# A change to a kernel

A Trainium2 kernel in raw Bass. Each change is traced through the code before it is run; then its result is given, and at the end why.

## The inputs

From the reference program:

~~~python
kernel_name = 'mk_xattn_ffn_d1_seqx_r4_acd5a2'
~~~

The reference program's inputs, by name, type and shape:

~~~text
x: float32 [16, 256, 256]
ctx_1024: float32 [16, 256, 256]
L0_xattn_Wq: float32 [256, 256]
L0_xattn_Wk: float32 [256, 256]
L0_xattn_Wv: float32 [256, 256]
L0_xattn_Wo: float32 [256, 256]
L0_ffn_gate_w: float32 [2, 256]
L0_ffn_w1: float32 [2, 256, 1024]
L0_ffn_b1: float32 [2, 1024]
L0_ffn_w2: float32 [2, 1024, 256]
L0_ffn_b2: float32 [2, 256]
L0_ffn_sw1: float32 [256, 1024]
L0_ffn_sb1: float32 [1024]
L0_ffn_sw2: float32 [1024, 256]
L0_ffn_sb2: float32 [256]
~~~

## The kernel

This version passes the check below. Parts that the changes do not touch are left out, as marked.

~~~python
from contextlib import ExitStack
import concourse.bass as bass
from concourse import mybir
ALU = mybir.AluOpType
ACT = mybir.ActivationFunctionType
AX_X = mybir.AxisListType.X
F32 = mybir.dt.float32
F32R = mybir.dt.float32r
BF16 = mybir.dt.bfloat16
I32 = mybir.dt.int32
P = 128
BATCH, SEQ, D = 16, 256, 256
HEADS, HD = 16, 16
PAIRS = HEADS // 2
BLOCK = 64
NBLK = SEQ // BLOCK
HIDDEN = 1024
EXPERTS = 3
DC = D // P
TT = SEQ // P
HT = HIDDEN // P
UNITS = HT // 2
CHUNK = 2 * P
TILE = TT * P
YCOLS = D + 4
QUEUE = BATCH * SEQ + TILE
QROWS = 2 * QUEUE
SKIPPED = 1 << 20
FIRST_LEFT, SECOND_LEFT = BATCH, BATCH + 1
PLACE_STEPS, CHOOSE_STEPS = 5, 7
EPS = 1e-5
QSCALE = HD ** -0.5
HROW = 64
SLOTS3 = 3 * HD
ROWS = SLOTS3 + 2 * NBLK
DOUBLES = PAIRS * TT // 2
VISITS = DOUBLES // 2
S_JOBS = [("s", j) for j in range(2 * DOUBLES) if j // 2 % 2 == 0]
ST_JOBS = [("st", j) for j in range(HEADS)]
NEXT_JOBS = [("xT", 0), ("k", 0), ("q", 0), ("v", 0)]
OTHERS = ([("mT", 0), ("xT", 0), ("k", 0), ("xr", 0), ("q", 0)] + ST_JOBS
          + [("at", 0), ("wo", 0), ("v", 0), ("x2T", 0)])
FILLED = {0: ("up", 1), 2: ("down", 0), 4: ("up", 2), 6: ("down", 1)}
CYCLE = S_JOBS[:2] + [("rk", 0)] + S_JOBS[2:] + OTHERS
EARLY_GUESSED, GUESSED = (1, 3, 5, 7), (2, 3, 7)
WORK_BANKS = 3
BANK = {job: job[1] % 2 for job in S_JOBS}
BANK |= {job: (n + WORK_BANKS - 1) % WORK_BANKS for n, job in enumerate(OTHERS)}
BANK["rk", 0] = WORK_BANKS - 1
EVACUATED = {
    "s": ("max_done", PAIRS * TT), "mT": ("m_lo", 1),
    "xT": ("xT_lo", 1), "k": ("k_lo", 1), "q": ("q_lo", 1), "v": ("v_copied", 1),
    "st": ("exp_done", HEADS), "at": ("at_lo", 1), "wo": ("x1_done", 1),
    "x2T": ("x2_lo", 1), "xr": ("xr_lo", 1), "rk": ("ranked", 1),
}
PROJ_ORDER = (1, 0, 2, 3)
W1_PIECES = EXPERTS * DC * HIDDEN // 512
W2_PIECES = EXPERTS * HT // 2
EARLY_PIECES = 4
STAGES, LATE_STAGES = 7, 3
SLOTS = [n % STAGES for n in range(2 * STAGES)]
SLOTS += [n % LATE_STAGES for n in range(W1_PIECES + W2_PIECES - len(SLOTS))]
SEMS = (
    "ident_loaded indicator_loaded consts_loaded proj_loaded0 proj_loaded1 proj_loaded2 proj_loaded3 "
    "stage_loaded0 stage_loaded1 stage_loaded2 stage_loaded3 stage_loaded4 stage_loaded5 stage_loaded6 "
    "x_loaded res_loaded ctx_loaded first_q_bounced first_k_bounced q_bounced k_bounced "
    "q_spread0 q_spread1 k_spread0 k_spread1 m_bounced shift_spread w1_stored "
    "w1_loaded0 w1_loaded1 w1_loaded2 w1_loaded3 w1_again0 w1_again1 w1_again2 w1_again3 bias_loaded tile_x_loaded tile_y_loaded "
    "x_queued y_queued padded out_done "
    "xT_full q_full k_full v_full s_full mT_full st_full pv_done at_full wo_full x2T_full xr_full rk_full "
    "hid_full w2_done table_full "
    "proj_hi xT_hi q_hi k_hi c_hi v_copied mT_hi exp_done log_done guessed at_hi x2_hi xr_hi relu_done stage_hi table_relu "
    "table_hi level_hi "
    "bias_summed consts_made consts_read proj_lo stage_lo_dve ln1_step ln1_done ln2_step ln2_done xT_lo q_lo k_lo "
    "max_done m_lo inverted checked t_done at_lo x1_done gate_step masked ranked x2_lo xr_lo y_done r_done "
    "level_sum level_made ids_moved "
    "zeroed stage_lo_pool veps1_done veps2_done rstd1_done rstd2_done c_lo hl_done table_lo "
    "place_step placed left_made pad_made"
).split()
def R(ap):
    return ap.bitcast(F32R)
def flat(ap):
    return ap.rearrange("p a b -> p (a b)")
def xattn_ffn(nc, x, ctxT, wT, w1, w2, b1, b2, gate_w, ident, indicator, blocksum, headsum, places, out):
    with ExitStack() as ctx:
        def sb(name, shape, dt=F32):
            return ctx.enter_context(nc.sbuf_tensor(name, shape, dt))
        def ps(name, shape):
            return ctx.enter_context(nc.psum_tensor(name, shape, F32))
        sem = {name: ctx.enter_context(nc.semaphore(name)) for name in SEMS}
        wp_hi, wp_lo = sb("wp_hi", [P, 4, DC, D]), sb("wp_lo", [P, 4, DC, D])
        W1 = sb("W1", [P, EXPERTS, UNITS, 2, DC, CHUNK])
        w2_hi, w2_lo = sb("w2_hi", [P, EXPERTS * HT, D]), sb("w2_lo", [P, EXPERTS * HT, D])
        id32 = sb("id32", [P, P])
        before16, ones16 = sb("before16", [P, P], BF16), sb("ones16", [P, P], BF16)
        bias1 = sb("bias1", [P, EXPERTS * HT])
        bias2 = sb("bias2", [P, D])
        gate = sb("gate", [P, 2, D])
        bsum, hsum = sb("bsum", [P, 32]), sb("hsum", [P, NBLK, 32])
        xin, x1 = sb("xin", [P, TT, D]), sb("x1", [P, TT, D])
        xhat1, xhat2 = sb("xhat1", [P, TT, D]), sb("xhat2", [P, TT, D])
        yp = sb("yp", [P, TT, YCOLS])
        guess, check = sb("guess", [P, SEQ]), sb("check", [P, SEQ])
        xt, yt = sb("xt", [P, TT, D]), sb("yt", [P, TT, YCOLS])
        ctx_in = sb("ctx_in", [P, DC, SEQ])
        c_hi, c_lo = sb("c_hi_t", [P, DC, SEQ]), sb("c_lo_t", [P, DC, SEQ])
        a_hi, a_lo = sb("a_hi_t", [P, DC, SEQ]), sb("a_lo_t", [P, DC, SEQ])
        T = sb("T", [P, PAIRS, SEQ])
        qn = T[:, 0:4, :].rearrange("p (part c) t -> p part c t", part=2)
        kn = T[:, 4:8, :].rearrange("p (part c) t -> p part c t", part=2)
        QP, KP = sb("QP", [P, PAIRS, SEQ]), sb("KP", [P, PAIRS, SEQ])
        V = sb("V", [P, TT, HEADS, 32])
        PT = sb("PT", [P, 4, TT, SEQ])
        nmax = sb("nmax", [P, TT, HEADS * NBLK])
        mT = sb("mT", [P, 2, P])
        Xs, Xr = sb("Xs", [P, 2, DC, SEQ]), sb("Xr", [P, 2, DC, SEQ])
        level, level_row = sb("level", [P, 2, D]), sb("level_row", [P, P])
        bsel = sb("bsel", [P, HT])
        h32, hh, hl = (sb(n, [P, 2, 2, SEQ]) for n in ("h32", "hh", "hl"))
        stats, mv, rstd = sb("stats", [P, 2, TT, 6]), sb("mv", [P, 2, TT, 2]), sb("rstd", [P, 2, TT])
        veps, eps, power = sb("veps", [P, 2, TT]), sb("eps", [P, TT]), sb("power", [P, TT])
        pause, idle = sb("pause", [1, 1]), sb("idle", [1, 8])
        gsc, mask = sb("gsc", [P, 2, TT]), sb("mask", [P, TT], BF16)
        ids, rank, own, gap = (sb(n, [P, TT]) for n in ("ids", "rank", "own", "gap"))
        pos = sb("pos", [P, TT], I32)
        count, next0, next1 = sb("count", [P, 1]), sb("next0", [P, 1]), sb("next1", [P, 1])
        which, ahead, taken = sb("which", [P, 1]), sb("ahead", [P, 1]), sb("taken", [P, 1])
        chosen = sb("chosen", [P, 4], I32)
        left = sb("left", [P, 4], I32)
        work = ps("work", [P, WORK_BANKS, 512])
        nd = ps("nd", [P, 2, 2, SEQ])
        hid, acc = ps("hid", [P, 2, 2, SEQ]), ps("acc", [P, TT, D])
        scratch_q = nc.dram_tensor("scratch_q", [2, D, SEQ], F32, kind="Internal").ap()
        scratch_k = nc.dram_tensor("scratch_k", [2, D, SEQ], F32, kind="Internal").ap()
        scratch_m = nc.dram_tensor("scratch_m", [2, HEADS * NBLK, SEQ], F32, kind="Internal").ap()
        shift_rows = scratch_m.rearrange("h (b s p) t -> s (h b) p t", s=2, b=NBLK)
        xq = nc.dram_tensor("xq", [QROWS, D], F32, kind="Internal").ap()
        yq = nc.dram_tensor("yq", [QROWS, YCOLS], F32, kind="Internal").ap()
        w1q = nc.dram_tensor("w1q", [2, UNITS, P, 2 * DC * CHUNK], F32, kind="Internal").ap()
        out_rows = out.rearrange("n t d -> (n t) d")
        def w1_piece(n):
            e, c, half = n // 4, n // 2 % 2, n % 2
            us = slice(2 * half, 2 * half + 2)
            return (w1[:, e, c, 512 * half:512 * half + 512].rearrange("p (a b) -> p a b", a=2),
                    W1[:, e, us, 0, c, :], W1[:, e, us, 1, c, :])
        def w2_piece(n):
            return tuple(w[:, 2 * n:2 * n + 2, :] for w in (w2, w2_hi, w2_lo))
        pieces = [w1_piece(n) for n in range(4)] + [w2_piece(n) for n in range(4)]
        pieces += [w1_piece(n) for n in range(4, W1_PIECES)] + [w2_piece(n) for n in range(4, W2_PIECES)]
        def stage(n, like):
            s = (h32[:, 0], h32[:, 1], yp[:, :, :], *(PT[:, k] for k in range(4)))[SLOTS[n]]
            return flat(s)[:, 0:512].rearrange("p (a b) -> p a b", a=2)
        def loaded(n):
            return sem[f"stage_loaded{SLOTS[n]}"], 16 * SLOTS[:n + 1].count(SLOTS[n])
        def by_vector(n):
            return n % 2 == 1 and n < 2 * STAGES
        def low_done(n):
            return (sem["stage_lo_dve" if by_vector(n) else "stage_lo_pool"],
                    sum(by_vector(m) == by_vector(n) for m in range(n + 1)))
        def slot_pieces(k):
            return range(EARLY_PIECES + 2 * (k - 1), EARLY_PIECES + 2 * k)
        def guessed(i):
            return EARLY_GUESSED if type(i) is int and i < 3 else GUESSED
        def guess_count(i, p):
            done = guessed(i).index(p) + 1
            if type(i) is int and i < 3:
                return len(EARLY_GUESSED) * i + done
            return len(GUESSED) * i + 3 * (len(EARLY_GUESSED) - len(GUESSED)) + done
        def inverses(i, p):
            done = p + 1 - sum(q <= p for q in guessed(i))
            if type(i) is int and i < 3:
                return (PAIRS - len(EARLY_GUESSED)) * i + done
            return (PAIRS - len(GUESSED)) * i + done - 3 * (len(EARLY_GUESSED) - len(GUESSED))
        def shared_unit(n, u):
            if type(n) is int and n == BATCH - 1:
                return tile_unit(BATCH - 2, u) + UNITS
            return UNITS * n + u if type(n) is int and n < 2 else 2 * UNITS * (n - 1) + u
        def tile_unit(m, u):
            if type(m) is int and m >= BATCH - 1:
                return tile_unit(BATCH - 3, u) + UNITS * (m - BATCH + 4)
            if type(m) is int and m == BATCH - 2:
                return tile_unit(BATCH - 3, u) + UNITS
            return 2 * UNITS * m + UNITS + u
        block = ctx.enter_context(nc.Block())
        def spread_q(engine, half):
            for slot, part in enumerate((0, 1, 0)):
                src = scratch_q[part].rearrange("(p s d) t -> s d p t", s=2, d=HD)
                for s in range(2):
                    r, ps = HROW * s + HD * slot, slice(4 * half, 4 * half + 4)
                    engine.dma_start(QP[r:r + HD, ps, :], src[s][:, ps]).then_inc(sem[f"q_spread{half}"], 16)
        @block.sync
        def _(sp):
            def load_x(n, first=False):
                if not first:
                    sp.wait_ge(sem["ln1_done"], n)
                sp.dma_start(xin[:, :, :], x[n].rearrange("(t p) d -> p t d", p=P)).then_inc(sem["x_loaded"], 16)
            def load_residual(n, first=False):
                if not first:
                    sp.wait_ge(sem["y_done"], n)
                sp.dma_start(x1[:, :, :], x[n].rearrange("(t p) d -> p t d", p=P)).then_inc(sem["res_loaded"], 16)
            def load_ctx(n, first=False):
                if not first:
                    sp.wait_ge(sem["c_lo"], n)
                sp.dma_start(ctx_in[:, :, :], ctxT[n].rearrange("(c p) t -> p c t", p=P)) \
                    .then_inc(sem["ctx_loaded"], 16)
            def bounce(n, part_done, parts, scratch, done):
                sp.wait_ge(sem[part_done], n + 1)
                sp.dma_start(scratch.rearrange("h (c p) t -> p h c t", p=P), parts).then_inc(sem[done], 16)
            def spread_k(half):
                for slot, part in enumerate((0, 0, 1)):
                    src = scratch_k[part].rearrange("(p s d) t -> s d p t", s=2, d=HD)
                    for s in range(2):
                        r, ps = HROW * s + HD * slot, slice(4 * half, 4 * half + 4)
                        sp.dma_start(KP[r:r + HD, ps, :], src[s][:, ps]).then_inc(sem[f"k_spread{half}"], 16)
            def spread(half):
                spread_k(half)
                spread_q(sp, half)
            def bounces(n):
                bounce(n, "k_lo", kn, scratch_k, "k_bounced")
                bounce(n, "q_lo", qn, scratch_q, "q_bounced")
# ... lines 221 to 231 left out
            def store_w1(e):
                for n in range(8 + 4 * e, 12 + 4 * e):
                    sp.wait_ge(*low_done(n))
                sp.dma_start(w1q[e].rearrange("u p k -> p u k"), W1[:, 1 + e].rearrange("p u h c k -> p u (h c k)")) \
                    .then_inc(sem["w1_stored"], 16)
            def load_w1(dst, expert, u, done="w1_loaded"):
                sp.dma_start(dst[:, u].rearrange("p h c k -> p (h c k)"), w1q[bass.ds(expert, 1), u]
                             .rearrange("o p k -> (o p) k")).then_inc(sem[f"{done}{u}"], 16)
            def load_tile_x(n, row):
                sp.dma_start(xt[:, :, :], xq[bass.ds(row, TILE), :].rearrange("(t p) d -> p t d", p=P)) \
                    .then_inc(sem["tile_x_loaded"], 16)
            def load_tile_y(m, row):
                if type(m) is not int or m > 1:
                    sp.wait_ge(sem["out_done"], 32 * (m - 1))
                sp.dma_start(yt[:, :, :], yq[bass.ds(row, TILE), :].rearrange("(t p) d -> p t d", p=P)) \
                    .then_inc(sem["tile_y_loaded"], 16)
# ... lines 248 to 294 left out
            def load_projection(n):
                w = PROJ_ORDER[n]
                sp.dma_start(PT[:, w], wT[w]).then_inc(sem[f"proj_loaded{n}"], 16)
# ... lines 298 to 359 left out
        def _(pe):
# ... lines 361 to 372 left out
            def split_product(dst, stat, mov):
                steps = [(s, m) for c in range(len(stat)) for s, m in
                         ((stat[c][0], mov[c][0]), (stat[c][0], mov[c][1]), (stat[c][1], mov[c][0]))]
                for n, (s, m) in enumerate(steps):
                    mm = nc.tensor.matmul(dst, R(s), R(m), start=n == 0, stop=n == len(steps) - 1)
                return mm
            def transposes(bank, src, done):
                for c in range(DC):
                    for t in range(TT):
                        mm = nc.tensor.transpose(bank[:, SEQ * c + P * t:SEQ * c + P * t + P],
                                                 src[:, t, P * c:P * c + P], id32[:, :])
                mm.then_inc(sem[done], 1)
            def front_xT(n, bank=None):
                bank = claim(n - 1, ("xT", 0)) if bank is None else bank
                pe.wait_ge(sem["ln1_done"], n + 1)
                transposes(bank, xhat1, "xT_full")
            def front_project(n, name, w, src_hi, src_lo, ready, bank=None, tile=True):
                bank = claim(n - 1, (name, 0), tile=tile) if bank is None else bank
                pe.wait_ge(sem[ready], n + 1)
                for o in range(DC):
                    cols = slice(P * o, P * o + P)
                    mm = split_product(bank[:, SEQ * o:SEQ * o + SEQ],
                                       [(wp_hi[:, w, c, cols], wp_lo[:, w, c, cols]) for c in range(DC)],
                                       [(src_hi[:, c, :], src_lo[:, c, :]) for c in range(DC)])
                mm.then_inc(sem[f"{name}_full"], 1)
            def front_v(n, bank=None):
                bank = claim(n - 1, ("v", 0)) if bank is None else bank
                for t in range(TT):
                    rows = slice(P * t, P * t + P)
                    mm = split_product(bank[:, D * t:D * t + D],
                                       [(c_hi[:, c, rows], c_lo[:, c, rows]) for c in range(DC)],
                                       [(wp_hi[:, 2, c, :], wp_lo[:, 2, c, :]) for c in range(DC)])
                mm.then_inc(sem["v_full"], 1)
            def scores(i, d, more=True):
                if d % 2 == 0:
                    banks = [claim(i, ("s", 2 * d + s)) for s in range(2)]
                else:
                    banks = [flat(nd[:, s]) for s in range(2)]
                    if d > 1:
                        pe.wait_ge(sem["max_done"], 2 * (DOUBLES * i + d - 1))
                    elif type(i) is not int or i > 0:
                        pe.wait_ge(sem["t_done"], PAIRS * i)
                if d in (0, 2):
                    pe.wait_ge(sem[f"q_spread{d // 2}"], 96 * i + 96)
                    pe.wait_ge(sem[f"k_spread{d // 2}"], 96 * i + 96)
                t, g = d // (PAIRS // 2), d % (PAIRS // 2)
                for n in range(2):
                    for s in range(2):
                        rows = slice(HROW * s, HROW * s + SLOTS3)
                        mm = nc.tensor.matmul(banks[s][:, SEQ * n:SEQ * n + SEQ],
                                              R(QP[rows, 2 * g + n, P * t:P * t + P]), R(KP[rows, 2 * g + n, :]),
                                              start=True, stop=True)
                        if n == 1:
                            mm.then_inc(sem["s_full"], 1)
            def visit(i, v):
                scores(i, 2 * v)
                scores(i, 2 * v + 1)
            def maxima(i):
                bank = claim(i, ("mT", 0))
                pe.wait_ge(sem["max_done"], 2 * DOUBLES * (i + 1))
                nc.tensor.transpose(bank[:, 0:P], nmax[:, :, :].rearrange("q t r -> q (t r)"), id32[:, :]) \
                    .then_inc(sem["mT_full"], 1)
            def scores_t(i, p, more):
# ... lines 436 to 438 left out
                for t in range(TT):
                    for s in range(2):
                        rows = slice(HROW * s, HROW * s + ROWS)
                        mm = nc.tensor.matmul(banks[s][:, SEQ * t:SEQ * t + SEQ], R(KP[rows, p, P * t:P * t + P]),
                                              R(QP[rows, p, :]), start=True, stop=True)
                        if t == TT - 1:
                            mm.then_inc(sem["st_full"], 1)
            def values(i, p):
                if p == 0:
                    pe.wait_ge(sem["v_copied"], i + 1)
                if p >= 2:
                    pe.wait_ge(sem["t_done"], PAIRS * i + p - 1)
                pe.wait_ge(sem["exp_done"], HEADS * i + 2 * p + 2)
                for kind in range(2):
                    for s in range(2):
                        for t in range(TT):
                            r = 32 * (2 * s + t)
                            mm = nc.tensor.matmul(nd[r:r + 32, p % 2, kind, :],
                                                  V[:, t, 2 * p + s, :] if kind == 0 else bsum[:, :],
                                                  PT[:, (2 * p + s) % 4, t, :], start=True, stop=True)
                mm.then_inc(sem["pv_done"], 1)
            def attention_out(i, more):
                bank = claim(i, ("at", 0), more).rearrange("p (c t) -> p c t", c=DC)
                pe.wait_ge(sem["t_done"], PAIRS * (i + 1))
                pairs = T[:, :, :].rearrange("p (c q) t -> p q c t", c=DC)
                for r in range(NBLK):
# ... lines 465 to 482 left out
            def prep_tokens(i, more):
                bank = claim(i, ("x2T", 0), more)
                pe.wait_ge(sem["ln2_done"], i + 1)
                transposes(bank, xhat2, "x2T_full")
            def tile_tokens(n, bank):
                pe.wait_ge(sem["tile_x_loaded"], 16 * n)
                transposes(bank, xt, "xr_full")
            def ranks(n, bank):
                pe.wait_ge(sem["masked"], n + 1)
                nc.tensor.matmul(bank[:, 0:TT], before16[:, :], mask[:, :], start=True, stop=False,
                                 skip_group_check=True)
                nc.tensor.matmul(bank[:, 1:3], ones16[:, :], mask[:, 0:1].to_broadcast([P, 2]), start=False,
                                 stop=False, skip_group_check=True)
                nc.tensor.matmul(bank[:, 2:3], ones16[:, :], mask[:, 1:2], start=False, stop=True,
                                 skip_group_check=True).then_inc(sem["rk_full"], 1)
            def up(g, u, weights, tokens):
                if type(g) is not int or g >= 2:
                    pe.wait_ge(sem["relu_done"], 2 * (g - 1))
                for a in range(2):
                    cols = slice(P * a, P * a + P)
                    mm = split_product(hid[:, u % 2, a, :],
                                       [(weights[:, u, 0, c, cols], weights[:, u, 1, c, cols]) for c in range(DC)],
                                       [(tokens[:, 0, c, :], tokens[:, 1, c, :]) for c in range(DC)])
                mm.then_inc(sem["hid_full"], 1)
# ... lines 507 to 519 left out
            def shared_up(n, u):
                if u == 0:
                    pe.wait_ge(sem["x2_lo"], n + 1)
                up(shared_unit(n, u), u, W1[:, 0], Xs)
# ... lines 524 to 534 left out
            def tile_up(m, u, weights=W1[:, 1], tokens=Xr):
                if u == 0:
                    pe.wait_ge(sem["xr_lo"], m)
                if type(m) is not int or m < FIRST_LEFT:
                    pe.wait_ge(sem[f"w1_loaded{u}"], 16 * m)
                elif m == FIRST_LEFT:
                    pe.wait_ge(sem[f"w1_again{u}"], 16)
                up(tile_unit(m, u), u, weights, tokens)
# ... lines 543 to 563 left out
            def fill(n, m, tile, p, expert):
                if tile:
                    way, u = FILLED.get(p, (None, 0))
                    if way == "up":
                        tile_up(m, u)
                    elif way == "down":
                        tile_down(m, u, expert)
                elif n >= 0 and p in (1, 3):
                    shared_down(n, 2 + p // 2)
            def iteration(i, shared, tile, more):
# ... lines 574 to 611 left out
                scores_t(i, 0, more)
                for p in range(PAIRS):
                    fill(n, m, tile, p, expert)
                    if p + 1 < PAIRS:
                        scores_t(i, p + 1, more)
                    values(i, p)
# ... lines 618 to 637 left out
            pe.wait_ge(sem["proj_lo"], 1)
            front_project(0, "k", 1, c_hi, c_lo, "c_lo", flat(nd[:, 1]))
            pe.wait_ge(sem["proj_lo"], 2)
            front_project(0, "q", 0, a_hi, a_lo, "xT_lo", flat(nd[:, 0]))
            pe.wait_ge(sem["proj_lo"], 3)
            front_v(0, flat(acc))
            pe.wait_ge(sem["consts_made"], 1)
            for name in ("xT_lo", "q_lo", "k_lo", "v_copied"):
                pe.wait_ge(sem[name], 1)
            iteration(0, False, False, True)
            pe.wait_ge(*low_done(2 * STAGES - 1))
            pe.wait_ge(*low_done(len(pieces) - 1))
            iteration(1, True, False, True)
            iteration(2, True, False, True)
            iteration(3, True, True, True)
            with pe.Fori(4, BATCH - 1) as i:
                iteration(i, True, True, True)
            iteration(BATCH - 1, True, True, False)
            last = BATCH - 1
            pe.wait_ge(sem["x2_lo"], BATCH)
            ranks(last, work[:, 2, :])
            expert = pe.value_load(chosen[0:1, 1:2], min_val=0, max_val=1)
            tile_down(last - 1, 0, expert)
            tile_up(last - 1, 2)
            tile_down(last - 1, 1, expert)
            tile_up(last - 1, 3)
            tile_down(last - 1, 2, expert)
            shared_up(last, 0)
            tile_down(last - 1, 3, expert)
            shared_up(last, 1)
            shared_down(last, 0)
            shared_up(last, 2)
            shared_down(last, 1)
            shared_up(last, 3)
            tile_tokens(last, work[:, 0, :])
            shared_down(last, 2)
            tile_up(last, 0)
            shared_down(last, 3)
            tile_up(last, 1)
            expert = pe.value_load(chosen[0:1, 3:4], min_val=0, max_val=1)
            tiles = ((last, W1[:, 1], Xr), (FIRST_LEFT, W1[:, 0], Xs), (SECOND_LEFT, W1[:, 2], Xr))
            for (m, weights, tokens), after in zip(tiles, tiles[1:] + (None,)):
                tile_down(m, 0, expert)
                tile_up(m, 2, weights, tokens)
                tile_down(m, 1, expert)
                tile_up(m, 3, weights, tokens)
                if after:
                    tile_tokens(after[0], work[:, (after[0] - last) % 2, :])
                tile_down(m, 2, expert)
                if after:
                    tile_up(after[0], 0, after[1], after[2])
                tile_down(m, 3, expert)
                if after:
                    tile_up(after[0], 1, after[1], after[2])
                    expert = after[0] - FIRST_LEFT
        @block.scalar
        def _(act):
            def high(i, full, src, dst, done, scale=1.0):
                act.wait_ge(sem[full], i + 1)
                nc.scalar.activation(R(dst), src, ACT.Copy, scale=scale).then_inc(sem[done], 1)
            def work_bank(name, shape="p (c t) -> p c t"):
                return work[:, BANK[(name, 0)], :].rearrange(shape, c=2)
            def front_x(n, src_x=None):
                high(n, "xT_full", work_bank("xT") if src_x is None else src_x, a_hi[:, :, :], "xT_hi")
            def front_k(n, src=None):
                high(n, "k_full", work_bank("k") if src is None else src, kn[:, 0], "k_hi")
            def front_q(n, src=None):
                high(n, "q_full", work_bank("q") if src is None else src, qn[:, 0], "q_hi", QSCALE)
            def front_v(n, src_v=None):
                src_v = work_bank("v") if src_v is None else src_v
                act.wait_ge(sem["v_full"], n + 1)
                for b in range(2):
                    rows = slice(BLOCK * b, BLOCK * b + BLOCK)
                    last = nc.scalar.activation(V[rows, :, :, HD * b:HD * b + HD],
                                                src_v[rows].rearrange("p t (h d) -> p t h d", h=HEADS), ACT.Copy)
                last.then_inc(sem["v_copied"], 1)
            def context_high(n):
                act.wait_ge(sem["ctx_loaded"], 16 * n + 16)
                if type(n) is not int or n > 0:
                    act.wait_ge(sem["v_full"], n)
                nc.scalar.activation(R(c_hi[:, :, :]), ctx_in[:, :, :], ACT.Copy).then_inc(sem["c_hi"], 1)
            def split_high(n):
                act.wait_ge(*loaded(n))
                nc.scalar.activation(R(pieces[n][1]), stage(n, pieces[n][1]), ACT.Copy).then_inc(sem["stage_hi"], 1)
            def exps(i, j):
                act.wait_ge(sem["st_full"], HEADS * i + j + 1)
                if j % 2 == 0:
                    act.wait_ge(sem["pv_done"], PAIRS * i + max(j // 2 - 1, 0))
                nc.scalar.activation(PT[:, j % 4].rearrange("p t q -> p (t q)"), work[:, BANK[("st", j)], :],
                                     ACT.Exp).then_inc(sem["exp_done"], 1)
            def guess_inverse(i, p):
                act.wait_ge(sem["pv_done"], PAIRS * i + p + 1)
                act.wait_ge(sem["t_done"], PAIRS * i + p)
                nc.scalar.activation(guess[:, :], nd[:, p % 2, 1, :], ACT.Ln).then_inc(sem["log_done"], 1)
                act.wait_ge(sem["log_done"], guess_count(i, p))
                nc.scalar.activation(guess[:, :], guess[:, :], ACT.Exp, scale=-1.0).then_inc(sem["guessed"], 1)
            def relu(g, u, bias):
                act.wait_ge(sem["hid_full"], g + 1)
                if type(g) is not int or g >= 2:
                    act.wait_ge(sem["hl_done"], 2 * (g - 1))
                    act.wait_ge(sem["w2_done"], g - 1)
                for a in range(2):
                    for dst in (h32[:, u % 2, a, :], R(hh[:, u % 2, a, :])):
                        last = nc.scalar.activation(dst, hid[:, u % 2, a, :], ACT.Relu,
                                                    bias=bias[:, 2 * u + a:2 * u + a + 1])
                    last.then_inc(sem["relu_done"], 1)
            def shared_relu(n, u):
                relu(shared_unit(n, u), u, bias1[:, 0:HT])
            def tile_relu(n, u):
                if u == 0:
                    act.wait_ge(sem["bias_loaded"], 16 * n)
                relu(tile_unit(n, u), u, bsel)
            def tile_high(n, src, tokens=Xr):
                high(n - 1, "xr_full", src, tokens[:, 0], "xr_hi")
            def tokens_high(i):
                high(i, "x2T_full", work_bank("x2T"), Xs[:, 0], "x2_hi")
            def table_relu(e):
                act.wait_ge(sem["w2_done"], UNITS)
                act.wait_ge(sem["hl_done"], 2 * UNITS)
                if e:
                    act.wait_ge(sem["table_lo"], e)
                    act.wait_ge(sem["table_full"], e)
                cols = bias1[:, HT * (1 + e):HT * (2 + e), None].to_broadcast([P, HT, P])
                for h in (h32[:, :, :, :], R(hh[:, :, :, :])):
                    last = nc.scalar.activation(h.rearrange("p u a (k m) -> p (u a k) m", m=P), cols, ACT.Relu)
                last.then_inc(sem["table_relu"], 1)
            def level_high(e):
                act.wait_ge(sem["level_sum"], e + 1)
                nc.scalar.activation(R(level[:, 1 - e, :]), xt[:, e, :], ACT.Copy).then_inc(sem["level_hi"], 1)
            def splits(i, k):
                if type(i) is int and i == 0:
                    for n in slot_pieces(k):
                        split_high(n)
            def iteration(i, shared, tile, more):
                n, m = i - 1, i - 2
                if more and shared:
                    context_high(i + 1)
                for u in range(UNITS):
                    splits(i, u + 1)
                    if tile or shared and u < UNITS - 1:
                        shared_relu(n, u)
                    if type(i) is int and i == 2 and u == 1:
                        level_high(0)
                        level_high(1)
                if more and not shared:
                    context_high(i + 1)
                high(i, "mT_full", work[:, BANK[("mT", 0)], 0:P], mT[:, 0, :], "mT_hi")
                splits(i, 5)
                if more:
                    front_x(i + 1)
                    front_k(i + 1)
                if tile:
                    tile_high(m, work_bank("xr"))
                splits(i, 6)
                if more:
                    front_q(i + 1)
                if tile:
                    tile_relu(m, 0)
                elif shared:
                    shared_relu(n, UNITS - 1)
                if not shared:
                    act.wait_ge(*low_done(2 * STAGES - 1))
                    act.wait_ge(*low_done(2 * STAGES - 2))
                exps(i, 0)
                exps(i, 1)
                for p in range(PAIRS):
                    if p == 2:
                        splits(i, 7)
                    if p == 5:
                        splits(i, 8)
                    if p + 1 < PAIRS:
                        exps(i, 2 * p + 2)
                        exps(i, 2 * p + 3)
                    if tile and p in FILLED and FILLED[p][0] == "up":
                        tile_relu(m, FILLED[p][1])
                    if p in guessed(i):
                        guess_inverse(i, p)
                    if type(i) is int and i == 1 and p == 6:
                        table_relu(0)
                splits(i, 9)
                if tile:
                    tile_relu(m, 3)
                high(i, "at_full", work_bank("at"), a_hi[:, :, :], "at_hi")
                splits(i, 10)
                if more:
                    front_v(i + 1)
# ... lines 824 to 830 left out
            def projection_high(n):
                w = PROJ_ORDER[n]
                act.wait_ge(sem[f"proj_loaded{n}"], 16)
                nc.scalar.activation(R(wp_hi[:, w]), PT[:, w], ACT.Copy).then_inc(sem["proj_hi"], 1)
            nc.scalar.preload_act_table_set("natural_log_exp_and_others")
            projection_high(0)
            context_high(0)
            projection_high(1)
            front_x(0, work[:, 2, :].rearrange("p (c t) -> p c t", c=2))
            front_k(0, nd[:, 1])
            front_q(0, nd[:, 0])
            projection_high(2)
            projection_high(3)
            act.wait_ge(sem["first_q_bounced"], 16)
            act.wait_ge(sem["consts_made"], 1)
            for half in range(2):
                spread_q(act, half)
            act.wait_ge(sem["zeroed"], 11)
            front_v(0, acc[:, :, :])
            for n in range(EARLY_PIECES):
                split_high(n)
            iteration(0, False, False, True)
            iteration(1, True, False, True)
            iteration(2, True, False, True)
            iteration(3, True, True, True)
            with act.Fori(4, BATCH - 1) as i:
                iteration(i, True, True, True)
            iteration(BATCH - 1, True, True, False)
            last = BATCH - 1
            tile_relu(last - 1, 2)
            tile_relu(last - 1, 3)
            for u in range(UNITS):
                shared_relu(last, u)
            tile_high(last, work[:, 0, :].rearrange("p (c t) -> p c t", c=2))
            tile_relu(last, 0)
            tile_relu(last, 1)
            tiles = ((last, bsel, Xr), (FIRST_LEFT, bias1[:, HT:2 * HT], Xs), (SECOND_LEFT, bias1[:, 2 * HT:3 * HT], Xr))
            for (m, bias, tokens), after in zip(tiles, tiles[1:] + (None,)):
                for u in (2, 3):
                    relu(tile_unit(m, u), u, bias)
                if after:
                    tile_high(after[0], work[:, (after[0] - last) % 2, :].rearrange("p (c t) -> p c t", c=2), after[2])
                    for u in (0, 1):
                        relu(tile_unit(after[0], u), u, after[1])
        @block.vector
        def _(dve):
            def low(i, hi_done, src, hi, dst, done, scale=1.0):
                dve.wait_ge(sem[hi_done], i + 1)
                nc.vector.scalar_tensor_tensor(out=R(dst), in0=src, scalar=scale, in1=hi, op0=ALU.mult,
                                               op1=ALU.subtract).then_inc(sem[done], 1)
            def work_bank(name):
                return work[:, BANK[(name, 0)], :].rearrange("p (c t) -> p c t", c=2)
            def norm_stats(i, src, which):
                step = f"ln{which + 1}_step"
                for t in range(TT):
                    last = nc.vector.bn_stats(stats[:, which, t, :], src[:, t, :])
                last.then_inc(sem[step], 1)
                dve.wait_ge(sem[step], 2 * i + 1)
                nc.vector.memset(pause[0:1, :], 0.0)
                for t in range(TT):
                    last = nc.vector.bn_aggr(mv[:, which, t, :], stats[:, which, t, :])
                last.then_inc(sem[step], 1)
            def norm_apply(i, src, dst, which):
                dve.wait_ge(sem[f"rstd{which + 1}_done"], i + 1)
                for t in range(TT):
                    last = nc.vector.tensor_scalar(dst[:, t, :], src[:, t, :], mv[:, which, t, 0:1],
                                                   rstd[:, which, t:t + 1], ALU.subtract, ALU.mult)
                last.then_inc(sem[f"ln{which + 1}_done"], 1)
            def norm1_stats(n):
                dve.wait_ge(sem["x_loaded"], 16 * n + 16)
                norm_stats(n, xin, 0)
            def norm1_apply(n):
                if type(n) is not int or n > 0:
                    dve.wait_ge(sem["xT_full"], n)
                norm_apply(n, xin, xhat1, 0)
            def front_xT(n, src=None):
                low(n, "xT_hi", work_bank("xT") if src is None else src, a_hi[:, :, :], a_lo[:, :, :], "xT_lo")
            def front_k(n, src=None):
                low(n, "k_hi", work_bank("k") if src is None else src, kn[:, 0], kn[:, 1], "k_lo")
            def front_q(n, src=None):
                low(n, "q_hi", work_bank("q") if src is None else src, qn[:, 0], qn[:, 1], "q_lo", QSCALE)
            def maximum(i, j):
                dve.wait_ge(sem["s_full"], 2 * DOUBLES * i + j + 1)
                d, s = j // 2, j % 2
                t, g = d // (PAIRS // 2), d % (PAIRS // 2)
                bank = work[:, BANK["s", j], :] if d % 2 == 0 else flat(nd[:, s])
                nc.vector.tensor_reduce(nmax[:, t, :].rearrange("q (b s p) -> q s p b", s=2, b=NBLK)
                                        [:, s, 2 * g:2 * g + 2, :],
                                        bank.rearrange("q (n b k) -> q n b k", k=BLOCK, b=NBLK),
                                        AX_X, ALU.max, negate=True).then_inc(sem["max_done"], 1)
            def divide(i, p):
                dve.wait_ge(sem["pv_done"], PAIRS * i + p + 1)
                if p in guessed(i):
                    n = guess_count(i, p)
                    dve.wait_ge(sem["guessed"], n)
                    nc.vector.scalar_tensor_tensor(out=check[:, :], in0=nd[:, p % 2, 1, :], scalar=-1.0,
                                                   in1=guess[:, :], op0=ALU.mult, op1=ALU.mult)
                    nc.vector.tensor_tensor(T[:, p, :], nd[:, p % 2, 0, :], guess[:, :], ALU.mult) \
                        .then_inc(sem["checked"], 1)
                    dve.wait_ge(sem["checked"], n)
                    nc.vector.scalar_tensor_tensor(out=T[:, p, :], in0=check[:, :], scalar=2.0, in1=T[:, p, :],
                                                   op0=ALU.add, op1=ALU.mult).then_inc(sem["t_done"], 1)
                    return
                nc.vector.reciprocal(T[:, p, :], nd[:, p % 2, 1, :]).then_inc(sem["inverted"], 1)
                dve.wait_ge(sem["inverted"], inverses(i, p))
                nc.vector.tensor_tensor(T[:, p, :], nd[:, p % 2, 0, :], T[:, p, :], ALU.mult) \
                    .then_inc(sem["t_done"], 1)
            def residual(i):
                dve.wait_ge(sem["wo_full"], i + 1)
                dve.wait_ge(sem["res_loaded"], 16 * i + 16)
                nc.vector.tensor_tensor(x1[:, :, :], work_bank("wo"), x1[:, :, :], ALU.add) \
                    .then_inc(sem["x1_done"], 1)
            def norm2_stats(i):
                dve.wait_ge(sem["x1_done"], i + 1)
                norm_stats(i, x1, 1)
            def norm2_apply(i):
                if type(i) is not int or i > 0:
                    dve.wait_ge(sem["x2T_full"], i)
                    dve.wait_ge(sem["x_queued"], 32 * i)
                norm_apply(i, x1, xhat2, 1)
            def gate_scores(i, e):
                dve.wait_ge(sem["ln2_done"], i + 1)
                for t in range(TT):
                    last = nc.vector.tensor_tensor_reduce(
                        out=PT[:, e, t, :], in0=xhat2[:, t, :], in1=gate[:, e, :], scale=1.0, scalar=0.0,
                        op0=ALU.mult, op1=ALU.add, accum_out=gsc[:, e, t:t + 1])
                if e == 1:
                    last.then_inc(sem["gate_step"], 1)
            def choose(i):
                dve.wait_ge(sem["gate_step"], i + 1)
                if type(i) is not int or i > 0:
                    dve.wait_ge(sem["placed"], i)
                nc.vector.tensor_tensor(mask[:, :], gsc[:, 1, :], gsc[:, 0, :], ALU.is_gt) \
                    .then_inc(sem["masked"], 1)
            def rank_tokens(n):
                dve.wait_ge(sem["rk_full"], n + 1)
                if type(n) is not int or n > 0:
                    dve.wait_ge(sem["placed"], n)
                bank = work[:, BANK["rk", 0], :]
                nc.vector.tensor_scalar(rank[:, :], bank[:, 0:TT], count[:, 0:1], None, ALU.add)
                nc.vector.tensor_tensor(count[:, :], bank[:, 2:3], count[:, :], ALU.add).then_inc(sem["ranked"], 1)
            def shared_low(i):
                low(i, "x2_hi", work_bank("x2T"), Xs[:, 0], Xs[:, 1], "x2_lo")
            def tile_low(n, src, tokens=Xr):
                low(n - 1, "xr_hi", src, tokens[:, 0], tokens[:, 1], "xr_lo")
            def finish_shared(n):
                dve.wait_ge(sem["w2_done"], shared_unit(n, UNITS - 1) + 1)
                if type(n) is not int or n > 0:
                    dve.wait_ge(sem["y_queued"], 32 * n)
                nc.vector.tensor_tensor(yp[:, :, 0:D], acc[:, :, :], x1[:, :, :], ALU.add)
                nc.vector.tensor_scalar(yp[:, :, D:D + 1].bitcast(I32), ids[:, :, None], float(-QUEUE), None,
                                        ALU.add).then_inc(sem["y_done"], 1)
            def move_ids(n):
                dve.wait_ge(sem["placed"], n + 1)
                nc.vector.tensor_scalar(ids[:, :], ids[:, :], float(SEQ), None, ALU.add) \
                    .then_inc(sem["ids_moved"], 1)
            def finish_tile(n):
                dve.wait_ge(sem["w2_done"], tile_unit(n, UNITS - 1) + 1)
                dve.wait_ge(sem["tile_y_loaded"], 16 * n)
                nc.vector.tensor_tensor(yt[:, :, 0:D], acc[:, :, :], yt[:, :, 0:D], ALU.add) \
                    .then_inc(sem["r_done"], 1)
            def level_sum(e):
                dve.wait_ge(sem["table_full"], 2)
                nc.vector.tensor_tensor(xt[:, e, :], acc[:, e, :], bias2[:, :], ALU.add) \
                    .then_inc(sem["level_sum"], 1)
            def level_low(e):
                rows = slice(32, 64)
                dve.wait_ge(sem["level_hi"], e + 1)
                nc.vector.tensor_tensor(R(level[rows, 1 - e, :]), xt[rows, e, :], level[rows, 1 - e, :],
                                        ALU.subtract).then_inc(sem["level_made"], 1)
            def split_low(n):
                dve.wait_ge(sem["stage_hi"], n + 1)
                _, hi, lo = pieces[n]
                nc.vector.tensor_tensor(R(lo), stage(n, lo), hi, ALU.subtract).then_inc(sem["stage_lo_dve"], 1)
            def splits(i, k):
                if type(i) is int and i == 0:
                    for n in slot_pieces(k):
                        if by_vector(n):
                            split_low(n)
            def iteration(i, shared, tile, more):
                n, m = i - 1, i - 2
                norm1 = more and (type(i) is not int or i + 2 < BATCH)
                for v in range(VISITS):
                    for j in range(4 * v, 4 * v + 4):
                        maximum(i, j)
                    splits(i, v + 1)
                    if type(i) is int and i == 2 and v == 0:
                        level_sum(0)
                        level_sum(1)
                    if shared and v == 0:
                        rank_tokens(n)
# ... lines 1022 to 1038 left out
                if more:
                    front_q(i + 1)
                for p in range(PAIRS):
                    if p == 2:
                        splits(i, 7)
# ... lines 1044 to 1071 left out
            def projection_low(n):
                w = PROJ_ORDER[n]
                dve.wait_ge(sem["proj_hi"], n + 1)
                nc.vector.tensor_tensor(R(wp_lo[:, w]), PT[:, w], wp_hi[:, w], ALU.subtract) \
                    .then_inc(sem["proj_lo"], 1)
# ... lines 1077 to 1080 left out
            front_xT(0, work[:, 2, :].rearrange("p (c t) -> p c t", c=2))
            front_k(0, nd[:, 1])
            front_q(0, nd[:, 0])
            projection_low(2)
            dve.wait_ge(sem["indicator_loaded"], 16)
            dve.wait_ge(sem["consts_loaded"], 16 * 9)
            dve.wait_ge(sem["zeroed"], 11)
            nc.vector.tensor_copy(R(KP[:, :, :]), x1[:, 0, None, :].to_broadcast([P, PAIRS, SEQ])) \
                .then_inc(sem["consts_made"], 1)
            projection_low(3)
# ... lines 1091 to 1120 left out
        def _(pool):
            def apart(site):
                nc.gpsimd.tensor_tensor(idle[:, site:site + 1], eps[0:1, 0:1], eps[0:1, 0:1], ALU.add)
            def context_low(n):
                pool.wait_ge(sem["c_hi"], n + 1)
                nc.gpsimd.tensor_tensor(R(c_lo[:, :, :]), ctx_in[:, :, :], c_hi[:, :, :], ALU.subtract) \
                    .then_inc(sem["c_lo"], 1)
            def reciprocal_deviation(i, which):
                pool.wait_ge(sem[f"ln{which + 1}_step"], 2 * i + 2)
                nc.gpsimd.tensor_tensor(veps[:, which, :], mv[:, which, :, 1], eps[:, :], ALU.add) \
                    .then_inc(sem[f"veps{which + 1}_done"], 1)
                pool.wait_ge(sem[f"veps{which + 1}_done"], i + 1)
                nc.gpsimd.tensor_tensor(rstd[:, which, :], veps[:, which, :], power[:, :], ALU.pow) \
                    .then_inc(sem[f"rstd{which + 1}_done"], 1)
            def hidden_low(g, u):
                for a in range(2):
                    pool.wait_ge(sem["relu_done"], 2 * g + a + 1)
                    nc.gpsimd.tensor_tensor(R(hl[:, u % 2, a]), h32[:, u % 2, a], hh[:, u % 2, a],
                                            ALU.subtract).then_inc(sem["hl_done"], 1)
            def table_low(e):
                pool.wait_ge(sem["table_relu"], e + 1)
                nc.gpsimd.tensor_tensor(R(hl[:, :, :, :]), h32[:, :, :, :], hh[:, :, :, :], ALU.subtract) \
                    .then_inc(sem["table_lo"], 1)
            def place(n, choosing=True, at=0):
                start = PLACE_STEPS + (PLACE_STEPS + CHOOSE_STEPS) * (n - 1) if choosing else 0
                def wait(k):
                    pool.wait_ge(sem["place_step"], start + k)
# ... lines 1148 to 1157 left out
                wait(2)
                nc.gpsimd.tensor_tensor(gap[:, :], gap[:, :], mask[:, :], ALU.mult).then_inc(sem["place_step"], 1)
                wait(3)
                nc.gpsimd.tensor_tensor(gap[:, :], gap[:, :], own[:, :], ALU.add).then_inc(sem["place_step"], 1)
# ... lines 1162 to 1175 left out
                nc.gpsimd.tensor_copy(chosen[:, at + 1:at + 2], which[:, :]).then_inc(sem["place_step"], 1)
                nc.gpsimd.tensor_scalar(chosen[:, at:at + 1], ahead[:, :], which[:, 0:1], next0[:, 0:1], ALU.mult,
                                        ALU.add).then_inc(sem["place_step"], 1)
                nc.gpsimd.tensor_scalar(taken[:, :], which[:, :], float(TILE), None, ALU.mult) \
                    .then_inc(sem["place_step"], 1)
                wait(10)
# ... lines 1182 to 1188 left out
            def queue_x(n):
                pool.wait_ge(sem["ln2_done"], n + 1)
                apart(5)
                for t in range(TT):
                    pool.indirect_dma_start(out=xq, out_offset=bass.IndirectOffsetOnAxis(ap=pos[:, t:t + 1], axis=0),
                                            in_=xhat2[:, t, :], in_offset=None).then_inc(sem["x_queued"], 16)
            def queue_y(n):
                pool.wait_ge(sem["y_done"], n + 1)
                apart(6)
                for t in range(TT):
                    pool.indirect_dma_start(out=yq, out_offset=bass.IndirectOffsetOnAxis(ap=pos[:, t:t + 1], axis=0),
                                            in_=yp[:, t, :], in_offset=None).then_inc(sem["y_queued"], 16)
            def send_out(n):
                pool.wait_ge(sem["r_done"], n)
                apart(7)
                partly = dict(bounds_check=BATCH * SEQ - 1, oob_is_err=False)
                for t in range(TT):
                    rows = yt[:, t, D:D + 1].bitcast(I32)
                    pool.indirect_dma_start(out=out_rows, out_offset=bass.IndirectOffsetOnAxis(ap=rows, axis=0),
                                            in_=yt[:, t, 0:D], in_offset=None, **partly) \
                        .then_inc(sem["out_done"], 16)
            def load(n):
                if SLOTS[n] in SLOTS[:n]:
                    last = max(m for m in range(n) if SLOTS[m] == SLOTS[n])
                    pool.wait_ge(*low_done(last))
                elif SLOTS[n] >= LATE_STAGES:
                    pool.wait_ge(sem["proj_lo"], 2 if SLOTS[n] < LATE_STAGES + 2 else 4)
                pool.dma_start(stage(n, pieces[n][0]), pieces[n][0]).then_inc(loaded(n)[0], 16)
            def split_low(n):
                pool.wait_ge(sem["stage_hi"], n + 1)
                _, hi, lo = pieces[n]
                nc.gpsimd.tensor_tensor(R(lo), stage(n, lo), hi, ALU.subtract).then_inc(sem["stage_lo_pool"], 1)
            def split_and_load(n):
                if not by_vector(n):
                    split_low(n)
                if SLOTS[n] in SLOTS[n + 1:]:
                    load(SLOTS.index(SLOTS[n], n + 1))
            def shared_hidden(n, u):
                hidden_low(shared_unit(n, u), u)
            def tile_hidden(n, u):
                hidden_low(tile_unit(n, u), u)
            def splits(i, k):
                if type(i) is int and i == 0:
                    for n in slot_pieces(k):
                        split_and_load(n)
# ... lines 1234 to 1313 left out
            nc.gpsimd.tensor_copy(left[:, 1:2], next1[:, :])
            nc.gpsimd.tensor_scalar(left[:, 2:3], count[:, :], -1.0, float(BATCH * SEQ + QUEUE), ALU.mult, ALU.add)
            nc.gpsimd.tensor_copy(left[:, 3:4], count[:, :]).then_inc(sem["left_made"], 1)
            shared_hidden(last, 1)
# ... lines 1318 to 1330 left out
def kernel(**inputs):
# ... lines 1332 to 1334 left out
    def lay(a):
        return np.ascontiguousarray(a)
    def cols(w):
        w = np.asarray(w)
        return w.reshape(-1, P, w.shape[-1]).transpose(1, 0, 2)
# ... lines 1340 to 1349 left out
    headsum = seen.T[part // HD % NBLK][:, :, None] * same[:, None, :]
    indicator = np.zeros((2, HROW, SEQ), np.float32)
    for n in range(2 * NBLK):
        b = n % NBLK
# ... lines 1354 to 1360 left out
    arrays = {
# ... lines 1362 to 1369 left out
        "ident": np.eye(P, dtype=np.float32),
        "indicator": lay(indicator.reshape(P, SEQ)),
        "blocksum": lay(blocksum),
        "headsum": lay(headsum),
# ... lines 1374 to 1376 left out
    args = [nc.dram_tensor(name, a.shape, F32, kind="ExternalInput").ap() for name, a in arrays.items()]
    out = nc.dram_tensor("out", (BATCH, SEQ, D), F32, kind="ExternalOutput").ap()
# ... lines 1379 to 1382 left out
~~~

## The check

Each version is built for the chip and then run in the instruction-level simulator with its race detector on. The run must end, and the outputs must be finite and agree with the reference within bounds. A version can fail by a data race, a semaphore race, a deadlock, NaN or inf, wrong values, a read of memory that it has not written, or a refusal by the build. The simulator fills memory that was never written with NaN and refuses most reads of bytes that still belong to an earlier tile. The race detector takes semaphore waits and drains, with what follows from them, as order. Queue order serves between TensorE's matmuls and transposes, except in the row-tile case below; on another engine it does not order a compute instruction's write after an earlier compute instruction's read, whatever the distance. It also counts as data races, when nothing orders them, two engines on one PSUM bank and 32-partition quadrant, reads included; two matmuls from different row tiles of one tiling mode into one bank and quadrant; and two Pool instructions in which different Q7 cores both read or both write the same 16 partitions, the cores being counted from each operand's start partition. A wait on an engine's compute instruction covers its earlier compute instructions. Most reads of SBUF or PSUM bytes last written under another tensor's name are refused, padding included.

## Change 1, to the kernel above

~~~diff
--- before.py
+++ after.py
@@ -100,7 +100,7 @@
         xin, x1 = sb("xin", [P, TT, D]), sb("x1", [P, TT, D])
         xhat1, xhat2 = sb("xhat1", [P, TT, D]), sb("xhat2", [P, TT, D])
         yp = sb("yp", [P, TT, YCOLS])
-        guess, check = sb("guess", [P, SEQ]), sb("check", [P, SEQ])
+        guess, check = sb("guess", [P, 2, SEQ]), sb("check", [P, 2, SEQ])
         xt, yt = sb("xt", [P, TT, D]), sb("yt", [P, TT, YCOLS])
         ctx_in = sb("ctx_in", [P, DC, SEQ])
         c_hi, c_lo = sb("c_hi_t", [P, DC, SEQ]), sb("c_lo_t", [P, DC, SEQ])
@@ -727,10 +727,9 @@
                                      ACT.Exp).then_inc(sem["exp_done"], 1)
             def guess_inverse(i, p):
                 act.wait_ge(sem["pv_done"], PAIRS * i + p + 1)
-                act.wait_ge(sem["t_done"], PAIRS * i + p)
-                nc.scalar.activation(guess[:, :], nd[:, p % 2, 1, :], ACT.Ln).then_inc(sem["log_done"], 1)
+                nc.scalar.activation(guess[:, p % 2], nd[:, p % 2, 1, :], ACT.Ln).then_inc(sem["log_done"], 1)
                 act.wait_ge(sem["log_done"], guess_count(i, p))
-                nc.scalar.activation(guess[:, :], guess[:, :], ACT.Exp, scale=-1.0).then_inc(sem["guessed"], 1)
+                nc.scalar.activation(guess[:, p % 2], guess[:, p % 2], ACT.Exp, scale=-1.0).then_inc(sem["guessed"], 1)
             def relu(g, u, bias):
                 act.wait_ge(sem["hid_full"], g + 1)
                 if type(g) is not int or g >= 2:
@@ -923,12 +922,12 @@
                 if p in guessed(i):
                     n = guess_count(i, p)
                     dve.wait_ge(sem["guessed"], n)
-                    nc.vector.scalar_tensor_tensor(out=check[:, :], in0=nd[:, p % 2, 1, :], scalar=-1.0,
-                                                   in1=guess[:, :], op0=ALU.mult, op1=ALU.mult)
-                    nc.vector.tensor_tensor(T[:, p, :], nd[:, p % 2, 0, :], guess[:, :], ALU.mult) \
+                    nc.vector.scalar_tensor_tensor(out=check[:, p % 2], in0=nd[:, p % 2, 1, :], scalar=-1.0,
+                                                   in1=guess[:, p % 2], op0=ALU.mult, op1=ALU.mult)
+                    nc.vector.tensor_tensor(T[:, p, :], nd[:, p % 2, 0, :], guess[:, p % 2], ALU.mult) \
                         .then_inc(sem["checked"], 1)
                     dve.wait_ge(sem["checked"], n)
-                    nc.vector.scalar_tensor_tensor(out=T[:, p, :], in0=check[:, :], scalar=2.0, in1=T[:, p, :],
+                    nc.vector.scalar_tensor_tensor(out=T[:, p, :], in0=check[:, p % 2], scalar=2.0, in1=T[:, p, :],
                                                    op0=ALU.add, op1=ALU.mult).then_inc(sem["t_done"], 1)
                     return
                 nc.vector.reciprocal(T[:, p, :], nd[:, p % 2, 1, :]).then_inc(sem["inverted"], 1)
~~~

### Trace

1. The diff, hunk by hunk.
- Hunk 1: `guess` and `check` grow from [P, SEQ] to [P, 2, SEQ], fp32 SBUF.
- Hunk 2: `guess_inverse` on ScalarE loses `act.wait_ge(sem["t_done"], PAIRS * i + p)`. The Ln and the Exp now use `guess[:, p % 2]`. The Ln still reads PSUM `nd[:, p % 2, 1, :]`.
- Hunk 3: `divide` on VectorE uses `guess[:, p % 2]` and `check[:, p % 2]`. Its waits and increments are unchanged.

2. Space. Each tensor grows from 1024 to 2048 bytes per partition, 2 KiB in total. The kernel holds large tensors, so the sum is formed, in bytes per partition.
- wp_hi and wp_lo: 16384. W1: 3·4·2·2·256·4 = 49152. w2_hi and w2_lo: 2·24·256·4 = 49152. Running total 114688.
- id32 512, before16 and ones16 512, bias1 96, bias2 1024, gate 2048, bsum 128, hsum 512: 4832. Total 119520.
- xin, x1, xhat1, xhat2: 8192. yp 2080. guess and check now 4096. xt 2048. yt 2080. ctx_in 2048. c_hi, c_lo, a_hi, a_lo: 8192. Sum 28736. Total 148256.
- T, QP, KP: 24576. V 4096. PT 8192. nmax 512. mT 1024. Xs and Xr 8192. level 2048. level_row 512. bsel 32. h32, hh, hl: 12288. Sum 61472. Total 209728.
- Small tensors: stats 96, mv 32, rstd 16, veps 16, eps 8, power 8, pause 4, idle 32, gsc 16, mask 4, ids/rank/own/gap 32, pos 8, six [P, 1] tensors 24, chosen 16, left 16: 328. Total 210056.

The Trainium skill, "SBUF — State Buffer", gives about 208 KiB usable per partition, which is 212992 bytes. The margin is about 2,800 bytes before any alignment padding. About 60 tensors would need roughly 48 bytes of padding each to use it up. Most sizes are multiples of 512, so the build is expected to fit, with a small remaining risk.

3. Operands. `guess[:, p % 2]` is a [128, 256] fp32 view that starts at byte 0 or 1024 of the row, so it is element aligned. Each `scalar_tensor_tensor` and `tensor_tensor` keeps at most one PSUM input. The SBUF inputs start at partition 0. Nothing here is illegal.

4. First writes. `guess[:, p % 2]` is written by the Ln before the Exp reads it, under `log_done` at `guess_count(i, p)`. VectorE reads it after `dve.wait_ge(sem["guessed"], n)`. `check[:, p % 2]` is written in `divide` before the `checked` wait and read after it. Slot 0 is first used at i = 3, p = 2, and is written there before it is read. No unwritten byte is read.

5. What did the removed wait order for `guess`? The Ln of pair p overwrites a slot that VectorE read in an earlier `divide`. The remaining wait is `pv_done >= PAIRS * i + p + 1`, which is `values(i, p)` on TensorE. For p >= 2 that function first waits `pe.wait_ge(sem["t_done"], PAIRS * i + p - 1)`, meaning `divide(i, 0)` to `divide(i, p - 2)` are complete.
- i = 0, guessed (1, 3, 5, 7), all slot 1. The Ln of p = 3 needs pv_done 4, behind t_done 2, so `divide(0, 1)` is done. p = 5 lies behind t_done 4 and p = 7 behind t_done 6. Each covers the previous reader.
- i = 1, p = 1 follows `divide(0, 7)`. `values(1, 1)` has no t_done wait, but `scores(1, 1)` earlier on TensorE waits `t_done >= PAIRS * i` = 8.
- i = 3, guessed (2, 3, 7): slots 0, 1, 1. p = 2 and p = 3 use different slots. p = 7 lies behind t_done 30, which includes `divide(3, 3)` at count 28.
- i = 15: p = 7 lies behind t_done 126, the same pattern.

The write-after-read on `guess` is closed by the t_done wait in `values` and the one in `scores`.

6. `check` is touched only by VectorE. Each rewrite of a slot follows a `guessed` wait, which chains through pv_done to the t_done of the earlier reader, as in step 5. That is semaphore order, and it closes this point.

7. PSUM layout. `work` is [P, 3, 512] fp32, three banks. `nd` is [P, 2, 2, SEQ] fp32: `nd[:, 0]` is 512 values, one bank, and `nd[:, 1]` is another. Both kinds of pair p share the bank p % 2, on all four quadrants, since `r = 32 * (2 * s + t)` runs over 0, 32, 64, 96.

8. Can ScalarE's Ln and VectorE read one `nd` bank unordered? The Trainium skill, "PSUM — Partial Sum Buffer", states that two engines on one bank and quadrant collide, reads against reads included, and the check counts this as a race.
- `divide(i, p)` reads bank p % 2 only after `guessed` reaches n, which follows the Ln through `log_done`. Ordered.
- `divide(i, p - 1)` reads the other bank. This is the pair that the removed wait ordered, and it can now overlap the Ln without sharing a bank. At i = 3: the Ln of p = 3 reads bank `nd[:, 1]` while `divide(3, 2)` reads `nd[:, 0]` and `guess[:, 0]`.
- `divide(i, p - 2)` reads the same bank and is complete before `values(i, p)`, by its t_done wait.
- `divide(i, p + 2)` comes after `divide(i, p)` on VectorE, which has already waited on `guessed`.
- `maximum` reads `flat(nd[:, s])` in the same iteration before the maxima transpose, which waits `max_done >= 2 * DOUBLES * (i + 1)`. The call order in the TensorE `iteration` is partly left out, but `exps` and `values` come after it in the printed lines, and these waits are unchanged.

9. TensorE against the Ln. `values(i, p + 1)` writes the other bank. `values(i, p + 2)` writes the same bank after t_done `PAIRS * i + p + 1`, which is `divide(i, p)`, itself behind the Ln. `scores(i + 1, 1)` waits t_done 8(i + 1), behind the Ln of p = 7. No unordered pair remains.

10. What else did the removed wait cover for later ScalarE instructions? After it, ScalarE knew that `divide(i, p - 1)` was done. That instruction group touches T, `nd`, `guess` and `check`.
- `exps` writes PT and reads `work`. `relu` touches `hid`, `h32` and `hh`. `table_relu` has its own waits. None of these is touched by `divide`.
- `front_k` and `front_q` write `kn` and `qn` inside T in the next iteration, after `high(i, "at_full", ...)`. `attention_out` waits `t_done >= PAIRS * (i + 1)`, a higher count than the removed wait ever asked for.
- The removed wait also covered earlier VectorE work such as `splits` at i = 0. `relu` and `exps` run before the first `guess_inverse` of an iteration too, and `values` carries t_done to ScalarE one pair later through pv_done. Lines 1044 to 1071 of the VectorE iteration are left out, so interleaved work there is not checked.

11. Semaphores. No increment is added or removed. `log_done`, `guessed` and `checked` keep their counts: `guess_count(3, 2)` = 9 + 3 + 1 = 13, following 12 from three early iterations. Removing a wait cannot create a cycle. The arithmetic is the same, so the values do not move.

12. Weighing. No fault follows from the printed lines. The riskiest new access is the Ln's write of `guess[:, p % 2]` with its read of `nd[:, p % 2, 1, :]` without the direct wait. It is closed by `pe.wait_ge(sem["t_done"], PAIRS * i + p - 1)` in `values`, and across iterations by the t_done wait in `scores`. The remaining risks are the space margin of about 2,800 bytes and the unprinted VectorE lines. The forecast is a pass.

Verdict before the run: it passes the check (chance of passing: 82 in 100).

### Result

The version passed the check. It also gave the right result on a Trainium2 chip.

## Why change 1 passed

A near version failed with a data race:

~~~text
RaceCondition: Single-core race (core 0)
WRITE(check) without proper synchronization with prior op READ(check) which is DVE instruction #276, but this WRITE is only synchronized with DVE instructions through #275.
Prior Instruction I-6374 : DVE TensorScalarPtr wait:S[checked]>=13 out=[dt.float32@T_set+512:[[2048, 128], [1, 256]]] in=[dt.float32@check_set:[[256, 128], [1, 256]], 2, dt.float32@T_set+512:[[2048, 128], [1, 256]]] op0=AluOpType.add reverse0=False op1=AluOpType.mult reverse1=False apply_transpose=False is_tensor_scalar_addr=False is_scalar_tensor_tensor=True is_tensor_tensor_scan=False negate_second_output=False  update:S[t_done]++1
[cut]
~~~

From that version to this one:

~~~diff
--- before.py
+++ after.py
@@ -101,5 +101,5 @@
         xhat1, xhat2 = sb("xhat1", [P, TT, D]), sb("xhat2", [P, TT, D])
         yp = sb("yp", [P, TT, YCOLS])
-        guess, check = sb("guess", [P, 2, SEQ]), sb("check", [P, SEQ])
+        guess, check = sb("guess", [P, 2, SEQ]), sb("check", [P, 2, SEQ])
         xt, yt = sb("xt", [P, TT, D]), sb("yt", [P, TT, YCOLS])
         ctx_in = sb("ctx_in", [P, DC, SEQ])
@@ -923,10 +923,10 @@
                     n = guess_count(i, p)
                     dve.wait_ge(sem["guessed"], n)
-                    nc.vector.scalar_tensor_tensor(out=check[:, :], in0=nd[:, p % 2, 1, :], scalar=-1.0,
+                    nc.vector.scalar_tensor_tensor(out=check[:, p % 2], in0=nd[:, p % 2, 1, :], scalar=-1.0,
                                                    in1=guess[:, p % 2], op0=ALU.mult, op1=ALU.mult)
                     nc.vector.tensor_tensor(T[:, p, :], nd[:, p % 2, 0, :], guess[:, p % 2], ALU.mult) \
                         .then_inc(sem["checked"], 1)
                     dve.wait_ge(sem["checked"], n)
-                    nc.vector.scalar_tensor_tensor(out=T[:, p, :], in0=check[:, :], scalar=2.0, in1=T[:, p, :],
+                    nc.vector.scalar_tensor_tensor(out=T[:, p, :], in0=check[:, p % 2], scalar=2.0, in1=T[:, p, :],
                                                    op0=ALU.add, op1=ALU.mult).then_inc(sem["t_done"], 1)
                     return
~~~

The weak place is iteration 3 onward, where `GUESSED` is (2, 3, 7) and two guessed pairs are adjacent. The removed `act.wait_ge(sem["t_done"], PAIRS * i + p)` put the Ln of p = 3, and through `guessed` the whole of `divide(i, 3)`, behind `divide(i, 2)`. What remains is `pe.wait_ge(sem["t_done"], PAIRS * i + p - 1)` in `values`, which reaches back only to `divide(i, p - 2)`.

The near version kept one `check`. Its message names the prior read with `wait:S[checked]>=13` and `T_set+512`: `guess_count(3, 2)` is 13 and 2 · 256 is 512, so this is the last instruction of `divide(3, 2)`. The write's own line is cut from the message. The next write of `check` in the printed code is the first instruction of `divide(3, 3)`, which lies behind t_done 26 only, while that read raises t_done to 27; the write in `divide(3, 7)` lies behind t_done 30. The deciding rule comes from the check and the message: queue order on VectorE does not order a write after an earlier read. The original kernel's single `check` was protected by the removed wait.

With `check[:, p % 2]`, p = 2 uses slot 0 and p = 3 slot 1. A slot returns at least two pairs later, and its write lies behind `guessed`, `log_done`, `pv_done` and that `t_done` wait, or across iterations the `t_done >= PAIRS * i` wait in `scores`. `guess[:, p % 2]` is closed the same way.

The trace in hindsight. Steps 5 and 6 decided it: a slot's previous reader is at least two pairs back, and the `t_done` waits in `values` and `scores` cover it. No step's numbers are false. Step 6 borrowed the slot pattern of step 5 without naming p = 2 and p = 3 of iteration 3, the pair on which the near version failed. Step 12 named the Ln as the riskiest access; the near run points at `check`. Steps 8 and 10 rested on left-out lines of the TensorE and VectorE `iteration`, and step 2 on a guess about padding. The pass settles all three: the 210056 bytes fitted and no race was reported.

To carry over. When a cross-engine wait is removed and scratch is double-buffered instead, list every buffer that the wait ordered, including those that only VectorE touches, and check that each rewrite lies behind a semaphore covering the slot's last reader. Run the iterations where the schedule changes, as (1, 3, 5, 7) does to (2, 3, 7).
